# A change to a kernel

A Trainium2 kernel in Tile. Each change is traced through the code before it is run; then its result is given, and at the end why.

## The inputs

The reference program's inputs, by name, type and shape:

~~~text
x: float32 [4, 1024, 512]
ctx_1024: float32 [4, 2048, 512]
fside_BxSx1_0: float32 [4, 1024, 1]
L0_attn_wq_w: float32 [512, 512]
L0_attn_wq_b: float32 [512]
L0_attn_wk_w: float32 [512, 512]
L0_attn_wk_b: float32 [512]
L0_attn_wv_w: float32 [512, 512]
L0_attn_wv_b: float32 [512]
L0_attn_vq_w: float32 [512, 512]
L0_attn_vq_b: float32 [512]
L0_attn_vk_w: float32 [512, 512]
L0_attn_vk_b: float32 [512]
L0_attn_vv_w: float32 [512, 512]
L0_attn_vv_b: float32 [512]
L0_attn_wo_w: float32 [512, 512]
L0_attn_wo_b: float32 [512]
L0_xattn_weight: float32 [2048, 512, 2]
L0_xattn_bias: float32 [2048]
L0_ffn_ternary_weight: int32 [512, 512]
L0_ffn_bias: float32 [512]
L0_ffn_act_scale: float32 []
~~~

## The kernel

This version passes the check below.

~~~python
from contextlib import ExitStack
import concourse.bass as bass
import concourse.tile as tile
from concourse import mybir
from concourse._compat import with_exitstack
from concourse.masks import make_identity
F32 = mybir.dt.float32
AF = mybir.ActivationFunctionType
ALU = mybir.AluOpType
AX = mybir.AxisListType
PSUM = bass.MemoryType.PSUM
P = 128
B, S, D = 4, 1024, 512
NH, HD = 32, 16
NG = 8
FT = D // P
NT = S // P
VW = HD + 1
EPS = 1e-5
QB = 127.0
MAGIC = 12582912.0
FLT_MAX = 3.4028234663852886e38
@with_exitstack
def decoder_kernel(ctx: ExitStack, tc: tile.TileContext, a, out):
    nc = tc.nc
    outer = ctx.enter_context(tc.tile_pool(name="outer", bufs=1))
    ident = outer.tile([P, P], F32, tag="ident", name="ident")
    make_identity(nc, ident)
    eps = outer.tile([P, 1], F32, tag="eps", name="eps")
    nc.gpsimd.memset(eps, EPS)
    dram = ctx.enter_context(tc.tile_pool(name="dram", bufs=1, space=bass.MemoryType.DRAM))
    attn_d = [dram.tile([D, S], F32, tag=f"attn{b}", name=f"attn{b}") for b in range(B)]
    shared = ctx.enter_context(tc.tile_pool(name="shared", bufs=1))
    hand = Handed(tc, a, shared, attn_d, eps)
    with ExitStack() as attn:
        attention(attn, tc, a, attn_d, ident, shared, hand)
    with ExitStack() as rest:
        tail(rest, tc, a, out, ident, eps, hand)
class Handed:
    def __init__(self, tc, a, shared, attn_d, eps):
        self.eps = eps
        self.nc, self.a, self.shared, self.attn_d = tc.nc, a, shared, attn_d
        self.big, self.y, self.stats = {}, {}, {}
    def tokens(self, b, name):
        if b < 2:
            t = self.shared.tile([P, NT, NH * VW + 15], F32, tag="v_sb0", name=name)
            return t[:, :, 0:D]
        return self.shared.tile([P, NT, D], F32, tag="w_qk", name=name)
    def load_w_o(self):
        self.w_o = self.shared.tile([P, FT, D], F32, tag="w_v", name="w_o")
        self.b_o = self.shared.tile([P, D], F32, tag="b_o", name="b_o")
        self.nc.sync.dma_start(self.b_o, self.a["wo_b"].partition_broadcast(P))
        self.nc.sync.dma_start(self.w_o, self.a["wo_wT"].rearrange("(t p) f -> p t f", p=P))
    def load_attention(self, b, big):
        self.big[b] = big
        self.nc.sync.dma_start(
            big[:, 0 : FT * S].rearrange("p (t s) -> p t s", t=FT),
            self.attn_d[b].rearrange("(t p) s -> p t s", p=P),
        )
    def load_residual(self, b):
        nc = self.nc
        self.y[b] = self.tokens(b, f"y{b}")
        nc.sync.dma_start(self.y[b], self.a["x"][b].rearrange("(t p) f -> p t f", p=P))
        self.stats[b] = self.shared.tile([P, NT, 6], F32, tag=f"stats1_{b // 2}", name=f"stats1_{b}")
        if b % 2 == 0:
            for t in range(NT):
                nc.gpsimd.tensor_add(self.y[b][:, t, :], self.y[b][:, t, :], self.b_o)
    def means(self, stats, pool, name, t0=0, n=NT):
        mv = pool.tile([P, NT, 2], F32, tag="mv", name=f"mv{name}_{t0}")
        for t in range(t0, t0 + n):
            self.nc.vector.bn_aggr(mv[:, t, :], stats[:, t, :])
        return mv
    def deviations(self, mv, pool, name, t0=0, n=NT):
        nc = self.nc
        rstd = pool.tile([P, NT], F32, tag="rstd", name=f"rstd{name}_{t0}")
        nc.scalar.activation(rstd[:, t0 : t0 + n], mv[:, t0 : t0 + n, 1], AF.Sqrt, bias=self.eps, scale=1.0)
        nc.vector.reciprocal(rstd[:, t0 : t0 + n], rstd[:, t0 : t0 + n])
        return rstd
    def norm_stats(self, stats, pool, name):
        mv = self.means(stats, pool, name)
        return mv, self.deviations(mv, pool, name)
    def normalised(self, dst, src, mv, rstd, t):
        self.nc.vector.tensor_scalar(
            dst, src, mv[:, t, 0:1], rstd[:, t : t + 1], ALU.subtract, ALU.mult
        )
    def first_norm(self, b):
        x1 = self.big[b].rearrange("p (t s) -> p t s", t=NT)
        made = []
        def part(t0):
            if t0 == 0:
                made.extend(self.norm_stats(self.stats[b], self.shared, f"1_{b}"))
                self.nc.vector.tensor_copy(x1[:, :, 0], self.z0[:, b, :])
            for t in (t0, t0 + 1):
                self.normalised(x1[:, t, 1 : D + 1], self.y[b][:, t, :], *made, t)
        return x1, [lambda t0=t0: part(t0) for t0 in range(0, NT, 2)]
    def load_conv(self, m, pool):
        if m % 2 == 0:
            w = self.shared.tile([P, 6, S], F32, tag="qk3", name=f"w{m}")
        else:
            w = pool.tile([P, 6, S], F32, tag="w", name=f"w{m}")
        w = w.rearrange("p a s -> p (a s)").rearrange("p (i k o) -> p i k o", i=FT, k=3)
        for i in range(FT):
            self.nc.sync.dma_start(w[:, i, 0:2, :], self.a["conv_wT"][m % 4, i * P : (i + 1) * P, :, :])
        return w
    def sum_taps(self, w):
        for i in range(FT):
            self.nc.gpsimd.tensor_add(w[:, i, 2, :], w[:, i, 0, :], w[:, i, 1, :])
    def load_rest(self):
        nc, a, const = self.nc, self.a, self.shared
        self.z0 = const.tile([P, B, NT], F32, tag="z0", name="z0")
        nc.sync.dma_start(self.z0, a["fside"])
        self.b_c = const.tile([P, 16], F32, tag="b_c", name="b_c")
        nc.sync.dma_start(self.b_c, a["conv_b"])
        self.w_f = const.tile([P, FT, D], F32, tag="w_f", name="w_f")
        nc.gpsimd.dma_start(self.w_f, a["ternary_wT"].rearrange("(t p) f -> p t f", p=P))
        self.b_f = const.tile([P, D], F32, tag="b_f", name="b_f")
        nc.sync.dma_start(self.b_f, a["ffn_b"].partition_broadcast(P))
        self.magic = const.tile([P, 1], F32, tag="magic", name="magic")
        nc.gpsimd.memset(self.magic, MAGIC)
        self.sc = const.tile([P, 6], F32, tag="sc", name="sc")
        nc.sync.dma_start(self.sc[:, 0:1], a["act_scale"].partition_broadcast(P))
    def prepare_rest(self):
        nc = self.nc
        nc.gpsimd.tensor_scalar_add(self.w_f, self.w_f, -1.0)
        raw, scale, inv, ok, fin, tmp = (self.sc[:, i : i + 1] for i in range(6))
        nc.vector.tensor_tensor(ok, raw, raw, ALU.is_equal)
        nc.vector.tensor_scalar(fin, raw, FLT_MAX, None, ALU.is_le)
        nc.vector.tensor_mul(ok, ok, fin)
        nc.vector.tensor_scalar(tmp, raw, 1e-5, FLT_MAX, ALU.max, ALU.min)
        nc.vector.reciprocal(inv, tmp)
        nc.vector.tensor_mul(inv, inv, ok)
        nc.vector.tensor_mul(scale, tmp, ok)
        self.scale, self.inv = scale, inv
    def project(self, b, t, cols, pt, bias=False):
        nc = self.nc
        attn_t = self.big[b][:, 0 : FT * S].rearrange("p (t s) -> p t s", t=FT)
        for f in range(FT):
            nc.tensor.matmul(
                pt, attn_t[:, f, t * P : (t + 1) * P], self.w_o[:, f, cols], start=f == 0, stop=f == FT - 1
            )
        y = self.y[b]
        if bias:
            nc.vector.tensor_add(y[:, t, cols], y[:, t, cols], self.b_o[:, cols])
        nc.vector.tensor_add(y[:, t, cols], pt, y[:, t, cols])
        if cols.stop == D:
            nc.vector.bn_stats(self.stats[b][:, t, :], y[:, t, :])
def attention(ctx, tc, a, attn_d, ident, shared, hand):
    nc = tc.nc
    const = ctx.enter_context(tc.tile_pool(name="aconst", bufs=1))
    w_qk = shared.tile([P, 2 * FT, D], F32, tag="w_qk", name="w_qk")
    w_q, w_k = w_qk[:, 0:FT, :], w_qk[:, FT : 2 * FT, :]
    w_v = shared.tile([P, FT, D], F32, tag="w_v", name="w_v")
    b_q = const.tile([P, FT], F32, tag="b_q", name="b_q")
    b_k = const.tile([P, FT], F32, tag="b_k", name="b_k")
    b_v = const.tile([P, D], F32, tag="b_v", name="b_v")
    def big_slot(b, name):
        return shared.tile([P, NT * (D + 1)], F32, tag=f"big{b % 2}", name=name)
    def load_x(b):
        t = big_slot(b, f"xT{b}")[:, 0 : FT * S].rearrange("p (t s) -> p t s", t=FT)
        for f in range(FT):
            nc.sync.dma_start(t[:, f, :], a["xT"][b, f * P : (f + 1) * P, :])
        return t
    once = ctx.enter_context(tc.tile_pool(name="aonce", bufs=1))
    v_sb = []
    for i in range(2):
        t = (once if i else shared).tile([P, NT, NH * VW + 15], F32, tag=f"v_sb{i}", name=f"v_sb{i}")
        nc.gpsimd.memset(t, 1.0)
        v_sb.append(t)
    ones_row = once.tile([P, 1], F32, tag="ones_row", name="ones_row")
    nc.vector.tensor_reduce(
        ones_row, ident.rearrange("p (j r) -> p r j", j=4)[:, HD, :], AX.X, ALU.add
    )
    q_ts, k_ts, rbcs = [], [], []
    for n, pool in ((3, shared), (1, once)):
        t = pool.tile([P, 2 * n, S], F32, tag=f"qk{n}", name=f"qk{n}")
        for i in range(n):
            nc.gpsimd.memset(t[:, i, :], 0.0)
            q_ts.append(t[:, i, :])
            nc.vector.tensor_copy(t[:, n + i, :], ones_row.to_broadcast([P, S]))
            k_ts.append(t[:, n + i, :])
    for i in range(2):
        t = once.tile([P, S], F32, tag=f"rbc{i}", name=f"rbc{i}")
        nc.gpsimd.memset(t, 0.0)
        rbcs.append(t)
    packs = ctx.enter_context(tc.tile_pool(name="packs", bufs=1))
    small = ctx.enter_context(tc.tile_pool(name="asmall", bufs=2))
    dpool = ctx.enter_context(tc.tile_pool(name="rec_d", bufs=2, space=bass.MemoryType.DRAM))
    ctx.enter_context(tc.manual_schedule())
    setup = ExitStack()
    sp = setup.enter_context(tc.tile_pool(name="setup", bufs=2))
    xts = {}
    rows_of_v = big_slot(1, "rows_of_v")[:, 0 : 2 * FT * D].rearrange("p (t m) -> p t m", m=D)
    setup_ps = ExitStack()
    ps = setup_ps.enter_context(tc.tile_pool(name="setup_ps", bufs=8, space=PSUM))
    idle = sp.tile([P, P], F32, tag="idle", bufs=1, name="idle")
    nc.vector.memset(idle, 0.0)
    pt = ps.tile([P, P], F32, tag="ps", name="idle_ps")
    for n in range(10):
        nc.tensor.matmul(pt, idle, idle, start=True, stop=True)
    for which, (w, v, dst) in enumerate((("wq", "vq", b_q), ("wk", "vk", b_k), ("wv", "vv", None))):
        w_n = sp.tile([P, FT, D], F32, tag="w_n", name=f"w_n{which}")
        v_t = sp.tile([P, FT, D], F32, tag="v_t", name=f"v_t{which}")
        for m in range(FT):
            rows = slice(m * P, (m + 1) * P)
            nc.sync.dma_start(w_n[:, m, :], a[f"{w}_w"][rows, :])
            (nc.scalar if which == 0 else nc.sync).dma_start(v_t[:, m, :], a[f"{v}_wT"][rows, :])
        v_n = w_v if which == 2 else rows_of_v[:, which * FT : (which + 1) * FT, :]
        w_b = sp.tile([P, D], F32, tag="w_b", name=f"w_b{which}")
        v_b = sp.tile([P, FT], F32, tag="v_bc", name=f"v_b{which}")
        if dst is None:
            dst = sp.tile([P, FT], F32, tag="b_vc", bufs=1, name="b_vc")
        def bias(w=w, v=v, dst=dst, v_n=v_n, w_b=w_b, v_b=v_b):
            nc.sync.dma_start(v_n, a[f"{v}_w"].rearrange("(t p) m -> p t m", p=P))
            nc.sync.dma_start(w_b, a[f"{w}_b"].partition_broadcast(P))
            nc.sync.dma_start(v_b, a[f"{v}_bc"])
            nc.vector.tensor_mul(v_n, v_n, w_b.unsqueeze(1).to_broadcast([P, FT, D]))
            nc.vector.tensor_reduce(dst, v_n, AX.X, ALU.add)
            nc.vector.tensor_add(dst, dst, v_b)
        if which == 2:
            bias()
            b_d = dpool.tile([D], F32, tag="b_v", bufs=1, name="b_vd")
            nc.gpsimd.dma_start(b_d.rearrange("(t p) -> p t", p=P), dst)
            nc.gpsimd.dma_start(b_v, b_d.partition_broadcast(P))
            break
        if which == 1:
            xts[0] = load_x(0)
        bias()
        w_d = (w_q, w_k)[which]
        pts = [ps.tile([P, D], F32, tag="ps", name=f"fold{which}_{f}") for f in range(FT)]
        for m in range(FT):
            for f in range(FT):
                nc.tensor.matmul(
                    pts[f], w_n[:, m, f * P : (f + 1) * P], v_t[:, m, :], start=m == 0, stop=m == FT - 1
                )
        for f in range(FT):
            if f % 2:
                nc.scalar.copy(w_d[:, f, :], pts[f])
            else:
                nc.vector.tensor_copy(w_d[:, f, :], pts[f])
    setup_ps.close()
    ps_st = ctx.enter_context(tc.tile_pool(name="ps_st", bufs=4, space=PSUM))
    ps_nat = ctx.enter_context(tc.tile_pool(name="ps_nat", bufs=2, space=PSUM))
    units = [(b, g) for b in range(B) for g in range(NG)]
    NU = len(units)
    QW = 256
    HS = 32
    def to_quadrants(u, which, packed):
        dst = (q_ts, k_ts)[which][u % 4]
        for j in range(4):
            h = u % 2 * 4 + j
            nc.sync.dma_start(dst[32 * j : 32 * j + HD, :], packed[h * HD : (h + 1) * HD, :])
        if which == 0 and u >= 4:
            nc.sync.dma_start(dst[HD::32, :], dst[HD + 1 :: 32, :])
    late_rows = []
    def project(p, which, t0, n, packed):
        b, gg = divmod(p, 4)
        w, bias = ((w_q, b_q), (w_k, b_k))[which]
        cols = slice(t0, t0 + n)
        pt = ps_st.tile([P, QW], F32, tag="st", name=f"proj{p}_{which}_{t0}")
        for f in range(FT):
            nc.tensor.matmul(
                pt[:, 0:n], w[:, f, gg * P : (gg + 1) * P], xts[b][:, f, cols], start=f == 0, stop=f == FT - 1
            )
        nc.scalar.activation(packed[:, cols], pt[:, 0:n], AF.Identity, bias=bias[:, gg : gg + 1], scale=1.0)
        if t0 + n == S:
            to_quadrants(2 * p, which, packed)
            if which == 0 and p > 0:
                late_rows.append(lambda: to_quadrants(2 * p + 1, 0, packed))
            else:
                to_quadrants(2 * p + 1, which, packed)
    def fold_v(f, half):
        cols = slice(half * QW, half * QW + QW)
        pt = ps_st.tile([P, QW], F32, tag="st", name=f"fold2_{f}_{half}")
        for m in range(FT):
            nc.tensor.matmul(
                pt, w_n[:, m, f * P : (f + 1) * P], v_t[:, m, cols], start=m == 0, stop=m == FT - 1
            )
        nc.scalar.copy(w_v[:, f, cols], pt)
    def project_v(b, t, half):
        pt = ps_st.tile([P, QW], F32, tag="st", name=f"v{b}_{t}_{half}")
        cols = slice(half * QW, half * QW + QW)
        for f in range(FT):
            nc.tensor.matmul(
                pt, xts[b][:, f, t * P : (t + 1) * P], w_v[:, f, cols], start=f == 0, stop=f == FT - 1
            )
        nc.vector.tensor_add(
            v_sb[b % 2][:, t, 16 * half * VW : 16 * (half + 1) * VW].rearrange("p (c h) -> p c h", h=VW)[
                :, :, 0:HD
            ],
            pt.rearrange("p (c h) -> p c h", h=HD),
            b_v[:, cols].rearrange("p (c h) -> p c h", h=HD),
        )
    packed_of = {}
    def qk_pieces(p, which):
        def piece(t0, n):
            if t0 == 0:
                packed_of[p, which] = packs.tile(
                    [P, S], F32, tag=f"packed{which}", name=f"packed{p}_{which}"
                )
            project(p, which, t0, n, packed_of[p, which])
        parts = [(0, 192), (192, 192), (384, 192), (576, 192), (768, 128), (896, 128)]
        return [lambda part=part: piece(*part) for part in parts]
    def v_pieces(b, t):
        return [lambda half=half: project_v(b, t, half) for half in range(2)]
    def out_piece(b, t, half):
        pt = ps_st.tile([P, QW], F32, tag="st", name=f"po{b}_{t}_{half}")
        hand.project(b, t, slice(half * QW, half * QW + QW), pt)
    mxs, negs, o_sbs = {}, {}, {}
    def nat(u, i, pair, apart=False):
        qt, kh = divmod(i, 2)
        if i == 0 and pair == 0:
            mxs[u] = small.tile([P, NT, 4, 2], F32, tag="mx", name=f"mx{u}")
        if apart:
            pts = [ps_st.tile([P, 512], F32, tag="st", name=f"nats{u}_{i}_{pair}_{n}") for n in range(2)]
        else:
            pt = ps_nat.tile([P, 2, 512], F32, tag="nat", name=f"nat{u}_{i}_{pair}")
            pts = [pt[:, n, :] for n in range(2)]
        for n in range(2):
            r = 32 * (2 * pair + n)
            nc.tensor.matmul(
                pts[n],
                q_ts[u % 4][r : r + 32, qt * P : (qt + 1) * P],
                k_ts[u % 4][r : r + 32, kh * 512 : kh * 512 + 512],
                start=True,
                stop=True,
            )
        def reduce():
            if apart:
                for n in range(2):
                    j = 2 * pair + n
                    nc.vector.tensor_reduce(
                        mxs[u][:, qt, j, kh : kh + 1], pts[n], AX.X, ALU.max, negate=True
                    )
            else:
                nc.vector.tensor_reduce(
                    mxs[u][:, qt, 2 * pair : 2 * pair + 2, kh], pt, AX.X, ALU.max, negate=True
                )
            if i % 8 == 7 and pair == 1:
                half = i // 8
                ts = slice(4 * half, 4 * half + 4)
                negs[u, half] = small.tile([P, 4, 4], F32, tag=f"neg{half}", name=f"neg{u}_{half}")
                nc.vector.tensor_tensor(
                    negs[u, half].rearrange("p c t -> p t c"),
                    mxs[u][:, ts, :, 0],
                    mxs[u][:, ts, :, 1],
                    ALU.min,
                )
        return reduce
    def shift(u, half):
        pt = ps_st.tile([16, P], F32, tag="st", name=f"shift{u}_{half}")
        nc.tensor.transpose(pt, negs[u, half].rearrange("p c t -> p (c t)"), ident)
        rows = small.tile([16, P], F32, tag="rows", name=f"rows{u}_{half}")
        nc.vector.tensor_copy(rows, pt)
        for j in range(4):
            r = 32 * j + HD
            nc.sync.dma_start(
                q_ts[u % 4][r : r + 1, 512 * half : 512 * half + 512].rearrange("p (t q) -> p t q", t=4),
                rows[4 * j : 4 * j + 4, :],
            )
    ats = {}
    def scores(u, i, pair, wide=False):
        qq, kp = divmod(i, 4)
        made = []
        if wide:
            both = ps_nat.tile([P, 2, 512], F32, tag="nat", name=f"stw{u}_{i}_{pair}")
        for n in range(2):
            j = 2 * pair + n
            if wide:
                made.append((j, both[:, n, :]))
            else:
                made.append((j, ps_st.tile([P, 512], F32, tag="st", name=f"st{u}_{i}_{j}")))
        for k in range(2):
            kt = 2 * kp + k
            for j, st in made:
                r = 32 * j
                nc.tensor.matmul(
                    st[:, k * QW : k * QW + QW],
                    k_ts[u % 4][r : r + 32, kt * P : (kt + 1) * P],
                    q_ts[u % 4][r : r + 32, qq * QW : qq * QW + QW],
                    start=True,
                    stop=True,
                )
        def exponentials():
            for j, st in made:
                at = atp.tile([P, 512], F32, tag="at", name=f"at{u}_{i}_{j}")
                nc.scalar.activation(at, st, AF.Exp, scale=0.25)
                ats[u, i, j] = at
        return exponentials
    def weigh(u, i):
        b, g = units[u]
        qq, half = divmod(i, 2)
        av = ps_st.tile([P, QW], F32, tag="st", name=f"av{u}_{i}")
        for n in range(4):
            kt = 4 * half + n
            for j in range(4):
                c = 4 * g + j
                nc.tensor.matmul(
                    av[32 * j : 32 * j + 32, :],
                    v_sb[b % 2][:, kt, c * VW : c * VW + 32],
                    ats[u, 2 * i + n // 2, j][:, n % 2 * QW : n % 2 * QW + QW],
                    start=n == 0,
                    stop=n == 3,
                )
        if i == 0:
            o_sbs[u] = obuf.tile([P, S], F32, tag="o_sb", name=f"o_sb{u}")
        o = o_sbs[u][:, qq * QW : qq * QW + QW]
        if half == 0:
            nc.scalar.copy(o, av)
        else:
            nc.vector.tensor_add(o, av, o)
        if i == 7:
            stages.extend([lambda k=k: normalise(u, k) for k in range(4)])
    recs = {}
    def normalise(u, stage):
        b, g = units[u]
        o_sb, rbc = o_sbs[u], rbcs[u % 2]
        if stage == 0:
            den = small.tile([P, 32], F32, tag="den", name=f"den{u}")
            for j in range(4):
                nc.sync.dma_start(
                    den[32 * j : 32 * j + 32, :],
                    o_sb[32 * j + HD : 32 * j + HD + 1, :].rearrange("p (q r) -> p q r", r=32),
                )
            recs[u] = den
        elif stage == 1:
            rec = small.tile([P, 32], F32, tag="rec", name=f"rec{u}")
            nc.vector.reciprocal(rec, recs[u])
            rec_d = dpool.tile([4, S], F32, tag="rec_d", name=f"rec_d{u}")
            nc.sync.dma_start(rec_d.rearrange("j (q r) -> (j q) r", r=32), rec)
            recs[u] = rec_d
        elif stage == 2:
            for j in range(4):
                nc.sync.dma_start(
                    rbc[32 * j : 32 * j + HD, :], recs[u][j, :].partition_broadcast(HD)
                )
        else:
            o_n = onp.tile([P, 2, 512], F32, tag="o_n", name=f"o_n{u}")
            for half in range(2):
                cols = slice(512 * half, 512 * half + 512)
                nc.gpsimd.tensor_mul(
                    o_n[:, :, half * 256 : half * 256 + 256],
                    o_sb[:, cols].rearrange("p (s e) -> p e s", e=2),
                    rbc[:, cols].rearrange("p (s e) -> p e s", e=2),
                )
            for j in range(4):
                c = 4 * g + j
                for e in range(2):
                    r = c // 2 * 32 + e * HD
                    nc.sync.dma_start(
                        attn_d[c % 2 * 2 + b // 2][r : r + HD, b % 2 * 512 : b % 2 * 512 + 512],
                        o_n[32 * j : 32 * j + HD, e, :],
                    )
    weighing = []
    stages = []
    late_shift = []
    outs = [(0, t) for t in range(NT)] + [(2, t) for t in range(5)]
    out_pieces = [lambda b=b, t=t, half=half: out_piece(b, t, half) for b, t in outs for half in range(2)]
    folds = [lambda f=f, half=half: fold_v(f, half) for f in range(FT) for half in range(2)]
    for piece in qk_pieces(0, 0) + qk_pieces(0, 1) + folds[:5]:
        piece()
    for u in range(-1, NU):
        fill = []
        if (u + 3) % 2 == 0 and (u + 3) // 2 < NU // 2:
            fill += qk_pieces((u + 3) // 2, 0)
        elif u % 2 == 0 and u // 2 + 1 < NU // 2:
            fill += qk_pieces(u // 2 + 1, 1)
        if u == -1:
            fill = folds[5:] + fill
            fill += [piece for t in range(NT) for piece in v_pieces(0, t)]
        elif units[u][0] + 1 < B:
            fill += v_pieces(units[u][0] + 1, units[u][1])
        if u == -1:
            xts[1] = load_x(1)
        elif units[u][1] == 5 and units[u][0] + 2 < B:
            xts[units[u][0] + 2] = load_x(units[u][0] + 2)
        if u == -1 or u + 1 == NU:
            total, done = len(fill), 0
            for i in range(HS // 2):
                if u == -1:
                    after = [nat(0, i, 0), nat(0, i, 1, apart=True)]
                else:
                    after = [scores(u, i, i % 2), scores(u, i, 1 - i % 2, wide=True)]
                for work in after:
                    work()
                if i % 2 == 0 and weighing:
                    weigh(*weighing.pop(0))
                if u >= 0 and i % 2 == 1:
                    weighing.append((u, i // 2))
                if i == 1 and u >= 0:
                    hand.first_w = hand.load_conv(0, None)
                if i == 10 and u >= 0:
                    hand.sum_taps(hand.first_w)
                if i == 1 and late_shift:
                    shift(late_shift.pop(), 1)
                if i == 8 and u == -1:
                    shift(0, 0)
                if i in (2, 5, 8, 11) and stages:
                    stages.pop(0)()
                until = total * (i + 1) // (HS // 2)
                for piece in fill[done:until]:
                    piece()
                done = until
        else:
            for h in range(HS):
                i, half = divmod(h, 2)
                for work in (nat(u + 1, i, half), scores(u, i, 1 - half)):
                    work()
                if h % 4 == 1 and weighing:
                    weigh(*weighing.pop(0))
                if h == 2 and late_rows:
                    late_rows.pop()()
                if h % 4 == 3:
                    weighing.append((u, h // 4))
                    if h == 3:
                        shift(late_shift.pop(), 1)
                    elif h == 19:
                        shift(u + 1, 0)
                    if fill:
                        fill.pop(0)()
                    elif u > 24 or u == 24 and h > 24:
                        out_pieces.pop(0)()
                if h in (5, 9, 13, 20) and stages:
                    stages.pop(0)()
                if h == 5 and u == 24:
                    hand.load_w_o()
                    hand.load_attention(0, big_slot(0, "big0"))
                    hand.load_residual(0)
                    hand.load_rest()
                if h == 21 and u == 24:
                    hand.prepare_rest()
                if h == 5 and u == 29:
                    hand.load_attention(2, big_slot(1, "big2"))
                    hand.load_residual(2)
            assert not fill
        if u + 1 < NU:
            late_shift.append(u + 1)
        if u == -1:
            setup.close()
            atp = ctx.enter_context(tc.tile_pool(name="at", bufs=14))
            obuf = ctx.enter_context(tc.tile_pool(name="obuf", bufs=2))
            onp = ctx.enter_context(tc.tile_pool(name="onp", bufs=1))
    assert not out_pieces
    while weighing:
        weigh(*weighing.pop(0))
    stages.pop(0)()
    for part in hand.first_norm(0)[1]:
        part()
    while stages:
        stages.pop(0)()
def tail(ctx, tc, a, out, ident, eps, hand):
    nc = tc.nc
    bigs = ctx.enter_context(tc.tile_pool(name="bigs", bufs=1))
    wp = ctx.enter_context(tc.tile_pool(name="convw", bufs=1))
    fir = ctx.enter_context(tc.tile_pool(name="fir", bufs=2))
    stat = ctx.enter_context(tc.tile_pool(name="stat", bufs=2))
    cp = ctx.enter_context(tc.tile_pool(name="ctx", bufs=2))
    qp = ctx.enter_context(tc.tile_pool(name="quant", bufs=4))
    ps_c = ctx.enter_context(tc.tile_pool(name="ps_c", bufs=2, space=PSUM))
    ps_a = ctx.enter_context(tc.tile_pool(name="ps_a", bufs=2, space=PSUM))
    ps_o = ctx.enter_context(tc.tile_pool(name="ps_o", bufs=2, space=PSUM))
    ps_t = ctx.enter_context(tc.tile_pool(name="ps_t", bufs=2, space=PSUM))
    ctx.enter_context(tc.manual_schedule())
    b_f, scale, inv, b_c, magic = hand.b_f, hand.scale, hand.inv, hand.b_c, hand.magic
    now = 0
    later = []
    def after(steps, work):
        later.append((now + max(steps, 1), work))
    def step():
        nonlocal now
        now += 1
        due = [w for w in later if w[0] <= now]
        for w in due:
            later.remove(w)
        for w in due:
            w[1]()
    x1, firs = {}, {}
    def fir_parts(b):
        xf = fir.tile([P, 3, FT, 256], F32, tag="xf", name=f"xf{b}")
        pairs = x1[b][:, 0:FT, 0:D].rearrange("p t (m e) -> p t e m", e=2)
        shifted = x1[b][:, 0:FT, 1 : D + 1].rearrange("p t (m e) -> p t e m", e=2)
        nc.vector.tensor_tensor(xf[:, 0, :, :], pairs[:, :, 0, :], pairs[:, :, 1, :], ALU.subtract)
        nc.scalar.copy(xf[:, 2, :, :], pairs[:, :, 1, :])
        nc.vector.tensor_tensor(xf[:, 1, :, :], shifted[:, :, 1, :], pairs[:, :, 1, :], ALU.subtract)
        firs[b] = xf
    def project_out(b, tiles):
        for t in tiles:
            pt = ps_o.tile([P, D], F32, tag="o", name=f"po{b}_{t}")
            hand.project(b, t, slice(0, D), pt, bias=b % 2 == 1)
            step()
    def first_norm(b):
        x1[b], parts = hand.first_norm(b)
        parts.append(lambda: fir_parts(b))
        parts[0]()
        for n, part in zip((1, 2, 3, 4) if b == 1 else (1, 2, 2, 3), parts[1:]):
            after(n, part)
    ys2, stats2 = {}, {}
    us = {}
    order = [(n, t, b) for n, bs in enumerate(((0, 2), (1, 3))) for t in range(4) for b in bs]
    def load_ctx(k):
        if k < len(order):
            n, t, b = order[k]
            us[b, t] = cp.tile([P, 4, D], F32, tag="u", name=f"u{b}_{t}")
            nc.sync.dma_start(us[b, t], a["ctx"][b].rearrange("(g t p) s -> t p g s", g=4, p=P)[t])
    def gate(b, t, g, w):
        xf, u = firs[b], us[b, t]
        o = g * P
        pa = ps_a.tile([P, 256], F32, tag="a", name=f"pa{b}_{t}_{g}")
        pt = ps_c.tile([P, 2, 256], F32, tag="c", name=f"pc{b}_{t}_{g}")
        for dst, tap in ((pt[:, 0, :], 0), (pt[:, 1, :], 1), (pa, 2)):
            for i in range(FT):
                nc.tensor.matmul(dst, w[:, i, tap, o : o + P], xf[:, tap, i, :], start=i == 0, stop=i == FT - 1)
        ug = u[:, g, :].rearrange("p (m e) -> p e m", e=2)
        nc.vector.tensor_add(ug, pt, ug)
        nc.vector.tensor_add(ug, pa.unsqueeze(1).to_broadcast([P, 2, 256]), ug)
        nc.scalar.activation(
            u[:, g, :],
            u[:, g, :],
            AF.Tanh if g == 2 else AF.Sigmoid,
            bias=b_c[:, 4 * g + t : 4 * g + t + 1],
            scale=1.0,
        )
    def combine(b, t, k):
        u, y = us[b, t], ys2[b]
        ig, og, gg, fg = (u[:, i, :] for i in range(4))
        nc.gpsimd.tensor_mul(gg, ig, gg)
        nc.gpsimd.tensor_mul(fg, fg, x1[b][:, 4 + t, 0:D])
        nc.gpsimd.tensor_add(fg, fg, gg)
        def second():
            nc.scalar.activation(ig, fg, AF.Tanh)
            nc.gpsimd.tensor_add(y[:, 4 + t, :], fg, x1[b][:, 4 + t, 1 : D + 1])
            nc.gpsimd.tensor_mul(og, og, ig)
            nc.gpsimd.tensor_add(y[:, t, :], og, x1[b][:, t, 1 : D + 1])
            load_ctx(k + 2)
        def third():
            nc.vector.bn_stats(stats2[b][:, 4 + t, :], y[:, 4 + t, :])
            nc.vector.bn_stats(stats2[b][:, t, :], y[:, t, :])
        after(1, second)
        after(3, third)
    def second_norm(b, ahead=False):
        y = ys2[b]
        mv, rstd = hand.norm_stats(stats2[b], stat, f"2_{b}")
        def two(t):
            for tt in (t, t + 1):
                hand.normalised(y[:, tt, :], y[:, tt, :], mv, rstd, tt)
        two(0)
        for t in range(2, NT, 2):
            after(t // 2, lambda t=t: two(t))
        if ahead:
            quantise(b, 0)
            quantise(b, 1)
    xqs, xq_ts, stats3 = {}, {}, {}
    def quantise(b, t):
        x2 = ys2[b][:, t, :]
        xq = qp.tile([P, D], F32, tag="xq", name=f"xq{b}_{t}")
        nc.scalar.activation(xq, x2, AF.Identity, bias=magic, scale=inv)
        nc.vector.tensor_scalar(xq, xq, MAGIC, QB, ALU.subtract, ALU.min)
        nc.vector.tensor_scalar(xq, xq, -QB, scale, ALU.max, ALU.mult)
        xqs[b, t] = xq
    def turn(b, t):
        tr = ps_t.tile([P, FT, P], F32, tag="t", name=f"tr{b}_{t}")
        for f in range(FT):
            nc.tensor.transpose(tr[:, f, :], xqs[b, t][:, f * P : (f + 1) * P], ident)
        xq_t = qp.tile([P, FT, P], F32, tag="xq_t", name=f"xq_t{b}_{t}")
        nc.scalar.copy(xq_t, tr)
        xq_ts[b, t] = xq_t
    def feed(b, t):
        pt = ps_o.tile([P, D], F32, tag="o", name=f"pf{b}_{t}")
        for f in range(FT):
            nc.tensor.matmul(pt, xq_ts[b, t][:, f, :], hand.w_f[:, f, :], start=f == 0, stop=f == FT - 1)
        return pt
    def residual(b, t, pt):
        x2 = ys2[b][:, t, :]
        nc.vector.tensor_add(x2, pt, x2)
        nc.vector.bn_stats(stats3[b][:, t, :], x2)
    def third_norm(b, t0, n, spread):
        y = ys2[b]
        mv = hand.means(stats3[b], stat, f"3_{b}", t0, n)
        def finish(ts):
            for t in ts:
                hand.normalised(y[:, t, :], y[:, t, :], mv, rstds[b, t0], t)
                nc.sync.dma_start(out[b, t * P : (t + 1) * P, :], y[:, t, :])
        def deviations():
            rstds[b, t0] = hand.deviations(mv, stat, f"3_{b}", t0, n)
            if not spread:
                finish(range(t0, t0 + n))
        if not spread:
            deviations()
            return
        after(1, deviations)
        for m in range(n // 2):
            after(2 + m, lambda ts=(t0 + 2 * m, t0 + 2 * m + 1): finish(ts))
    def ff_bias(b, t):
        x2 = ys2[b][:, t, :]
        nc.vector.tensor_add(x2, x2, b_f)
    rstds = {}
    def feed_forward(batches):
        tiles = [(b, t) for b in batches for t in range(NT)]
        for b in batches:
            stats3[b] = stat.tile([P, NT, 6], F32, tag="stats3", name=f"stats3_{b}")
        turn(*tiles[0])
        quantise(*tiles[2])
        for k, (b, t) in enumerate(tiles):
            if k + 1 < len(tiles):
                turn(*tiles[k + 1])
            pt = feed(b, t)
            if k + 3 < len(tiles):
                quantise(*tiles[k + 3])
            ff_bias(b, t)
            residual(b, t, pt)
            end = len(tiles) - k
            group = {3: 2, 2: 1, 1: 1}.get(end, 4 if t % 4 == 3 else 0)
            if group:
                third_norm(b, t + 1 - group, group, end > 3)
            step()
    w_next = hand.first_w
    x1[0] = hand.big[0].rearrange("p (t s) -> p t s", t=NT)
    load_ctx(0)
    load_ctx(1)
    big1 = bigs.tile([P, NT * (D + 1)], F32, tag="big", name="big1")
    project_out(2, (5,))
    fir_parts(0)
    project_out(2, (6, 7))
    hand.load_attention(1, big1)
    first_norm(2)
    k = 0
    for n, batches in enumerate(((0, 2), (1, 3))):
        if n:
            for b in batches:
                if b == 3:
                    after(2, lambda: first_norm(1))
                project_out(b, range(NT))
            first_norm(3)
        for b in batches:
            ys2[b] = hand.tokens(b, f"y2_{b}")
            stats2[b] = stat.tile([P, NT, 6], F32, tag="stats2", name=f"stats2_{b}")
        for t in range(4):
            w = w_next
            for b in batches:
                for g in range(4):
                    gate(b, t, g, w)
                    if g == 3:
                        combine(b, t, k)
                        if t == 3 and b == batches[0]:
                            after(3, lambda b=b: second_norm(b, True))
                    if b == batches[0] and g == 0 and (n, t) != (1, 3):
                        w_next = hand.load_conv(4 * n + t + 1, wp)
                        after(3, lambda w=w_next: hand.sum_taps(w))
                    step()
                k += 1
        after(3, lambda b=batches[1]: second_norm(b))
        if n == 0:
            after(1, lambda: hand.load_attention(3, hand.shared.tile([P, NT * (D + 1)], F32, tag="big0", name="big3")))
            after(11, lambda: hand.load_residual(1))
            after(18, lambda: hand.load_residual(3))
        feed_forward(batches)
    while later:
        step()
def kernel(**inputs):
    import numpy as np
    import concourse.bacc as bacc
    from concourse.bass_utils import run_bass_kernel_spmd
    def at(name):
        return np.asarray(inputs[name])
    laid = {
        "x": at("x"),
        "xT": at("x").transpose(0, 2, 1),
        "ctx": at("ctx_1024"),
        "fside": at("fside_BxSx1_0").reshape(B, NT, P).transpose(2, 0, 1),
        "wo_wT": at("L0_attn_wo_w").T,
        "wo_b": at("L0_attn_wo_b"),
        "conv_wT": at("L0_xattn_weight").reshape(4, FT, P, D, 2).transpose(1, 3, 4, 0, 2).reshape(FT, D, 2, 4 * P),
        "conv_b": at("L0_xattn_bias").reshape(16, P).T,
        "ternary_wT": at("L0_ffn_ternary_weight").T,
        "ffn_b": at("L0_ffn_bias"),
        "act_scale": at("L0_ffn_act_scale").reshape(1),
    }
    for n in "qkv":
        laid[f"w{n}_w"] = at(f"L0_attn_w{n}_w")
        laid[f"w{n}_b"] = at(f"L0_attn_w{n}_b")
        laid[f"v{n}_wT"] = at(f"L0_attn_v{n}_w").T
        laid[f"v{n}_w"] = at(f"L0_attn_v{n}_w")
        laid[f"v{n}_bc"] = at(f"L0_attn_v{n}_b").reshape(FT, P).T
    nc = bacc.Bacc("TRN2", target_bir_lowering=False, num_devices=1)
    arrays, aps = {}, {}
    for name, v in laid.items():
        v = np.ascontiguousarray(v)
        arrays[f"in_{name}"] = v
        aps[name] = nc.dram_tensor(f"in_{name}", v.shape, mybir.dt.from_np(v.dtype), kind="ExternalInput").ap()
    out = nc.dram_tensor("out", (B, S, D), F32, kind="ExternalOutput").ap()
    with tile.TileContext(nc) as tc:
        decoder_kernel(tc, aps, out)
    r = run_bass_kernel_spmd(nc, [arrays], core_ids=[0])
    return r.results[0]["out"]
~~~

## The check

Each version is built for the chip and then run in the instruction-level simulator with its race detector on. The run must end, and the outputs must be finite and agree with the reference within bounds. A version can fail by a data race, a semaphore race, a deadlock, NaN or inf, wrong values, a read of memory that it has not written, or a refusal by the build. The simulator fills memory that was never written with NaN and refuses most reads of bytes that still belong to an earlier tile. Tile gives a tile its slot at its first write; tiles of one tag take their slots in the order in which the code first writes them, while other ready work may be reordered; a deadlock over slots is found when the kernel is built.

## Change 1, to the kernel above

~~~diff
--- before.py
+++ after.py
@@ -178,6 +178,11 @@
             q_ts.append(t[:, i, :])
             nc.vector.tensor_copy(t[:, n + i, :], ones_row.to_broadcast([P, S]))
             k_ts.append(t[:, n + i, :])
+    negs = []
+    for i in range(2):
+        t = once.tile([P, 32], F32, tag=f"neg{i}", name=f"neg{i}")
+        nc.gpsimd.memset(t, 0.0)
+        negs.append(t)
     for i in range(2):
         t = once.tile([P, S], F32, tag=f"rbc{i}", name=f"rbc{i}")
         nc.gpsimd.memset(t, 0.0)
@@ -298,14 +303,14 @@
                     [P, S], F32, tag=f"packed{which}", name=f"packed{p}_{which}"
                 )
             project(p, which, t0, n, packed_of[p, which])
-        parts = [(0, 192), (192, 192), (384, 192), (576, 192), (768, 128), (896, 128)]
+        parts = [(0, 176), (176, 176), (352, 176), (528, 176), (704, 160), (864, 160)]
         return [lambda part=part: piece(*part) for part in parts]
     def v_pieces(b, t):
         return [lambda half=half: project_v(b, t, half) for half in range(2)]
     def out_piece(b, t, half):
         pt = ps_st.tile([P, QW], F32, tag="st", name=f"po{b}_{t}_{half}")
         hand.project(b, t, slice(half * QW, half * QW + QW), pt)
-    mxs, negs, o_sbs = {}, {}, {}
+    mxs, turned, o_sbs = {}, {}, {}
     def nat(u, i, pair, apart=False):
         qt, kh = divmod(i, 2)
         if i == 0 and pair == 0:
@@ -338,24 +343,28 @@
             if i % 8 == 7 and pair == 1:
                 half = i // 8
                 ts = slice(4 * half, 4 * half + 4)
-                negs[u, half] = small.tile([P, 4, 4], F32, tag=f"neg{half}", name=f"neg{u}_{half}")
                 nc.vector.tensor_tensor(
-                    negs[u, half].rearrange("p c t -> p t c"),
+                    negs[half][:, 0:16].rearrange("p (c t) -> p t c", t=4),
                     mxs[u][:, ts, :, 0],
                     mxs[u][:, ts, :, 1],
                     ALU.min,
                 )
+                turned[u, half] = small.tile([P, 32], F32, tag=f"turned{half}", name=f"turned{u}_{half}")
+                nc.vector.transpose(turned[u, half], negs[half])
         return reduce
-    def shift(u, half):
-        pt = ps_st.tile([16, P], F32, tag="st", name=f"shift{u}_{half}")
-        nc.tensor.transpose(pt, negs[u, half].rearrange("p c t -> p (c t)"), ident)
-        rows = small.tile([16, P], F32, tag="rows", name=f"rows{u}_{half}")
-        nc.vector.tensor_copy(rows, pt)
+    rows_d = {}
+    def shift(u, half, first):
+        if first:
+            rows_d[u, half] = dpool.tile([4, 32, 32], F32, tag=f"rows_d{half}", name=f"rows_d{u}_{half}")
+            nc.sync.dma_start(rows_d[u, half].rearrange("i c r -> (i c) r"), turned[u, half])
+            return
         for j in range(4):
             r = 32 * j + HD
             nc.sync.dma_start(
-                q_ts[u % 4][r : r + 1, 512 * half : 512 * half + 512].rearrange("p (t q) -> p t q", t=4),
-                rows[4 * j : 4 * j + 4, :],
+                q_ts[u % 4][r : r + 1, 512 * half : 512 * half + 512].rearrange(
+                    "p (t i r) -> p t i r", t=4, i=4
+                ),
+                rows_d[u, half][:, 4 * j : 4 * j + 4, :].rearrange("i t r -> t i r"),
             )
     ats = {}
     def scores(u, i, pair, wide=False):
@@ -452,7 +461,6 @@
                     )
     weighing = []
     stages = []
-    late_shift = []
     outs = [(0, t) for t in range(NT)] + [(2, t) for t in range(5)]
     out_pieces = [lambda b=b, t=t, half=half: out_piece(b, t, half) for b, t in outs for half in range(2)]
     folds = [lambda f=f, half=half: fold_v(f, half) for f in range(FT) for half in range(2)]
@@ -490,10 +498,10 @@
                     hand.first_w = hand.load_conv(0, None)
                 if i == 10 and u >= 0:
                     hand.sum_taps(hand.first_w)
-                if i == 1 and late_shift:
-                    shift(late_shift.pop(), 1)
-                if i == 8 and u == -1:
-                    shift(0, 0)
+                if i < 2 and u >= 0:
+                    shift(u, 1, i == 0)
+                if i in (8, 10) and u == -1:
+                    shift(0, 0, i == 8)
                 if i in (2, 5, 8, 11) and stages:
                     stages.pop(0)()
                 until = total * (i + 1) // (HS // 2)
@@ -507,14 +515,14 @@
                     work()
                 if h % 4 == 1 and weighing:
                     weigh(*weighing.pop(0))
+                if h in (1, 3):
+                    shift(u, 1, h == 1)
+                if h in (17, 19):
+                    shift(u + 1, 0, h == 17)
                 if h == 2 and late_rows:
                     late_rows.pop()()
                 if h % 4 == 3:
                     weighing.append((u, h // 4))
-                    if h == 3:
-                        shift(late_shift.pop(), 1)
-                    elif h == 19:
-                        shift(u + 1, 0)
                     if fill:
                         fill.pop(0)()
                     elif u > 24 or u == 24 and h > 24:
@@ -532,8 +540,6 @@
                     hand.load_attention(2, big_slot(1, "big2"))
                     hand.load_residual(2)
             assert not fill
-        if u + 1 < NU:
-            late_shift.append(u + 1)
         if u == -1:
             setup.close()
             atp = ctx.enter_context(tc.tile_pool(name="at", bufs=14))
@@ -601,12 +607,14 @@
             n, t, b = order[k]
             us[b, t] = cp.tile([P, 4, D], F32, tag="u", name=f"u{b}_{t}")
             nc.sync.dma_start(us[b, t], a["ctx"][b].rearrange("(g t p) s -> t p g s", g=4, p=P)[t])
-    def gate(b, t, g, w):
+    def gate(b, t, g, w, between=None):
         xf, u = firs[b], us[b, t]
         o = g * P
         pa = ps_a.tile([P, 256], F32, tag="a", name=f"pa{b}_{t}_{g}")
         pt = ps_c.tile([P, 2, 256], F32, tag="c", name=f"pc{b}_{t}_{g}")
         for dst, tap in ((pt[:, 0, :], 0), (pt[:, 1, :], 1), (pa, 2)):
+            if tap == 1 and between:
+                between()
             for i in range(FT):
                 nc.tensor.matmul(dst, w[:, i, tap, o : o + P], xf[:, tap, i, :], start=i == 0, stop=i == FT - 1)
         ug = u[:, g, :].rearrange("p (m e) -> p e m", e=2)
@@ -619,7 +627,7 @@
             bias=b_c[:, 4 * g + t : 4 * g + t + 1],
             scale=1.0,
         )
-    def combine(b, t, k):
+    def combine(b, t, k, last):
         u, y = us[b, t], ys2[b]
         ig, og, gg, fg = (u[:, i, :] for i in range(4))
         nc.gpsimd.tensor_mul(gg, ig, gg)
@@ -634,20 +642,25 @@
         def third():
             nc.vector.bn_stats(stats2[b][:, 4 + t, :], y[:, 4 + t, :])
             nc.vector.bn_stats(stats2[b][:, t, :], y[:, t, :])
-        after(1, second)
-        after(3, third)
-    def second_norm(b, ahead=False):
+        after(2 if last else 1, second)
+        after(4 if last else 3, third)
+    def second_norm(b, ahead):
         y = ys2[b]
-        mv, rstd = hand.norm_stats(stats2[b], stat, f"2_{b}")
+        mv = hand.means(stats2[b], stat, f"2_{b}")
+        made = []
         def two(t):
+            if t == 0:
+                made.append(hand.deviations(mv, stat, f"2_{b}"))
             for tt in (t, t + 1):
-                hand.normalised(y[:, tt, :], y[:, tt, :], mv, rstd, tt)
-        two(0)
-        for t in range(2, NT, 2):
-            after(t // 2, lambda t=t: two(t))
+                hand.normalised(y[:, tt, :], y[:, tt, :], mv, made[0], tt)
         if ahead:
+            two(0)
             quantise(b, 0)
             quantise(b, 1)
+        else:
+            after(1, lambda: two(0))
+        for t in range(2, NT, 2):
+            after(t // 2 + (not ahead), lambda t=t: two(t))
     xqs, xq_ts, stats3 = {}, {}, {}
     def quantise(b, t):
         x2 = ys2[b][:, t, :]
@@ -686,9 +699,9 @@
         if not spread:
             deviations()
             return
-        after(1, deviations)
+        after(2, deviations)
         for m in range(n // 2):
-            after(2 + m, lambda ts=(t0 + 2 * m, t0 + 2 * m + 1): finish(ts))
+            after(3 + m, lambda ts=(t0 + 2 * m, t0 + 2 * m + 1): finish(ts))
     def ff_bias(b, t):
         x2 = ys2[b][:, t, :]
         nc.vector.tensor_add(x2, x2, b_f)
@@ -697,10 +710,9 @@
         tiles = [(b, t) for b in batches for t in range(NT)]
         for b in batches:
             stats3[b] = stat.tile([P, NT, 6], F32, tag="stats3", name=f"stats3_{b}")
-        turn(*tiles[0])
         quantise(*tiles[2])
         for k, (b, t) in enumerate(tiles):
-            if k + 1 < len(tiles):
+            if 0 < k < len(tiles) - 1:
                 turn(*tiles[k + 1])
             pt = feed(b, t)
             if k + 3 < len(tiles):
@@ -737,9 +749,10 @@
             w = w_next
             for b in batches:
                 for g in range(4):
-                    gate(b, t, g, w)
+                    last = (b, t, g) == (batches[1], 3, 3)
+                    gate(b, t, g, w, (lambda: [turn(batches[0], tt) for tt in (0, 1)]) if last else None)
                     if g == 3:
-                        combine(b, t, k)
+                        combine(b, t, k, last)
                         if t == 3 and b == batches[0]:
                             after(3, lambda b=b: second_norm(b, True))
                     if b == batches[0] and g == 0 and (n, t) != (1, 3):
@@ -747,7 +760,7 @@
                         after(3, lambda w=w_next: hand.sum_taps(w))
                     step()
                 k += 1
-        after(3, lambda b=batches[1]: second_norm(b))
+        after(4, lambda b=batches[1]: second_norm(b, False))
         if n == 0:
             after(1, lambda: hand.load_attention(3, hand.shared.tile([P, NT * (D + 1)], F32, tag="big0", name="big3")))
             after(11, lambda: hand.load_residual(1))
~~~

### Trace

1. The diff, in order.
   - `negs` becomes two `once` tiles [128,32] F32, zeroed by GpSimd.
   - The q/k pieces become 4×176 + 2×160 columns.
   - `negs[u, half]` gives way to `negs[half]` plus a VectorE transpose into `turned`, tags `turned0/1`.
   - `shift` gains a store to the DRAM tile `rows_d` and a read back. The PSUM tile and `rows` go.
   - `late_shift` goes. The calls move to i 0/1, i 8/10, h 1/3 and h 17/19.
   - `gate` gains `between`.
   - `combine`'s delays grow by one for the last tile.
   - `second_norm` is split, and its second call moves to `after(4)`.
   - `third_norm`'s spread delays become 2 and 3 + m.
   - `feed_forward` turns tiles 0 and 1 early, inside the last gate.

2. Pieces. 4·176 = 704, then 864 and 1024, so `t0 + n == S` holds on the sixth part. The widest, 176, fits the 256-column PSUM tile. Closed.

3. Is the new layout right? The minimum writes column 4c + t with c = head and t = query tile. The Trainium skill's VectorE page says the transpose works on independent 32×32 blocks, so `turned[32i + col, r] = negs[32i + r, col]`. The store makes `rows_d[i, col, r]`. The read of columns 4j..4j+3 as (t, i, r) lands at 512·half + 128t + 32i + r, which is the query index. Columns 16..31 were zeroed by the memset before the transpose reads them. Input and output are both SBUF, fp32, [128,32]. Source [4,4,32] against destination [1,4,4,32] has equal counts, and the destination differs only by a leading one. Values are correct.

4. Are the shifts in time?
   - Half 0 of unit u+1 is complete at h = 15; store at 17, read at 19. The first `scores(u+1, 0)` comes in the next trip.
   - Half 1 of unit u ends at h = 31 of the previous trip; store at 1, read at 3, while columns from 512 on are first used at i = 8.
   - Trip −1: `nat(0,7,1)` at i = 7, store at 8, read at 10. Trip 31: i = 0 and 1.
   - `late_rows` at h = 2 writes another `q_ts` slot (u+3 modulo 4 against u modulo 4).

   Two buffers per tag are enough for `turned`, since each is read one or two half-steps after its write. Tile tracks the DRAM tile. Space shrinks by the removed `rows` (2×512 B) and `neg` tiles, against 256 B + 512 B added.

5. Early turns. Let N be `now` at gate (batches[0], t = 3, g = 3). `second_norm(b, True)` is due at N+3, behind the matching `third`, and fires after gate g = 1 of the second batch. It quantises tiles 0 and 1. The last gate has `now` = N+4, so both `xq` tiles exist. The two transposes use the two `ps_t` banks, not the gate's bank, between closed accumulation groups. In `feed_forward`, k = 1 turns tile 2 and k = 14 turns tile 15. Nothing is turned twice or missed.

6. Second batch's norm. Let M = N+5 be `now` when `feed_forward` starts. `combine(last)` gives `second` at N+6 = M+1 and `third` at N+8 = M+3. `second_norm` is due at M+4, `two(0)` at M+5, then M+6, M+7, M+8. `quantise(b1, 0)` runs in body k = 5, whose `now` is M+5, after the step that ran `two(0)`. Ordered.

7. Do `stat`'s two `mv` slots suffice? Group (b0,0..3) lives from M+3 to M+7 and `second_norm` from M+4 to M+8. The k = 7 body comes after the M+7 step, so two are live. At k = 11 a group lives until M+15. The k = 13 tile is finished at once, and k = 14 asks for one while the k = 11 tile is still live. At most two are live, so it fits if a freed slot can be taken in any order. Strict rotation would block. This remains a possibility only.

8. Does the extra step in `third_norm` meet anything due at a fixed time? Before `feed_forward`, with `now` = M and n = 0, the kernel runs `after(11, lambda: hand.load_residual(1))`, due at M+11. It calls `self.tokens(b, ...)`, which for b = 1 takes `tag="v_sb0"` in `shared`, bufs = 1. `ys2[0] = hand.tokens(b, f"y2_{b}")` holds that same slot.

9. Last users of `y2_0`. Body k = 7 has b = 0, t = 7, `now` = M+7, end = 9 and group = 4, so `third_norm(0, 4, 4, True)`. Deviations are due at M+9. `after(3 + m, ...)` gives `finish` of tiles 4, 5 at M+10 and of tiles 6, 7 at M+11. With the old delays they were M+9 and M+10, both ahead of M+11.

10. Who goes first at M+11? `due = [w for w in later if w[0] <= now]` keeps list order. `load_residual(1)` was appended at M, the `finish` at M+7, so the load is emitted first. Its `nc.sync.dma_start(self.y[b], ...)` is the first write of tile `y1` and needs `y2_0` released. That release needs `normalised(y[:, 6..7, :])` and `nc.sync.dma_start(out[...], y[:, t, :])` for t = 6, 7, all emitted later.

11. Can the order be undone? The tail runs under `tc.manual_schedule()`, so the written order stands. Both DMAs go through the sync engine: the load waits at the head for a slot that only the out DMAs behind it can free. The cycle is closed and does not depend on timing. `load_residual(3)` at M+18 comes after the second batch's last `finish`, spread group M+15 and immediate groups through k = 15, so that one is safe.

12. Forecast. The attention changes and the early turns hold. The `mv` slots of step 7 are only a possible fault. The `v_sb0` slot cycle at M+11 is certain in the written order and is found over slots at build time, before any value is computed. A deadlock is expected.

Verdict before the run: it deadlocks (chance of passing: 6 in 100).

### Result

The version deadlocked.

~~~text
DeadlockException: Deadlock detected!
Tile y1_23870 (needed by I-23871, InstDMACopy from kernel.py::63) is waiting for a slot of tag 'v_sb0' of pool 'shared' (bufs=1); all of that tag's slots are held by y2_0_22888.
Tile po1_2_24012 (needed by I-24013, InstMatmult from kernel.py::138) is waiting for a slot of tag 'o' of pool 'ps_o' (bufs=2); all of that tag's slots are held by po1_0_23993, po1_1_24001.
If the tiles on a line above must be live at the same time, raise bufs= for their tag or give some of them another tag.
  line 803, in kernel: with tile.TileContext(nc) as tc:
~~~

## Trying a fix

Steps 8 to 11 found this. `y1` waits for tag `v_sb0` in pool `shared` (bufs=1), held by `y2_0`. The `ps_o` line is its consequence: `po1_0` and `po1_1` await additions into `y1`, so `po1_2` gets no slot. The load must follow `y2_0`'s last output.

~~~diff
--- before.py
+++ after.py
@@ -764,5 +764,5 @@
         if n == 0:
             after(1, lambda: hand.load_attention(3, hand.shared.tile([P, NT * (D + 1)], F32, tag="big0", name="big3")))
-            after(11, lambda: hand.load_residual(1))
+            after(12, lambda: hand.load_residual(1))
             after(18, lambda: hand.load_residual(3))
         feed_forward(batches)
~~~

At M+12 the load is emitted after both `finish` calls of M+10 and M+11, so no release of `y2_0` lies behind it. Projection of batch 1 starts only at M+16, so `y1` is still loaded first. `load_residual(3)` stays at M+18, past the M+15 finish. The `mv` slots hold at most two live tiles. What remains is a race or wrong value in the new transposed shift path, which the build stop kept from running; that weighs little. Chance of passing: 88 in 100.

The patched version passed the check.

The pass confirms that moving the load one step is enough, and that two `mv` slots suffice. It covers the new shift path in the simulator only; the patched version was not run on a chip. The patch cures the fault. It gives up one step of the load's lead over batch 1's projection and keeps the whole change. Restoring `third_norm`'s old spread delays is another place to mend, at the cost of that part.

## Why change 1 failed

The rule, from `tc.manual_schedule()` and the build's message: where each engine keeps its written order and the tag has a single slot (bufs=1), a use of the old tile must not stand behind the new tile's first write on the same queue, nor behind other work that waits for that write. Before the change a whole step separated the last finish from the load, so the order of entries in `due` never had to decide between them.

On a chip. The build stops while the instructions are being ordered, so no program exists and nothing reaches a chip.

The trace in hindsight. The forecast was right. Steps 8 to 11 decided it, and they hold: at the tie the load stands first in the list.

Step 7's doubt about two `mv` slots is settled by the pass: the patched version keeps two, and its build found no deadlock. The attention changes and early turns also remain in it, so its pass covers them in the simulator.

To carry over. When a manually scheduled kernel's delays are lengthened, recompute the step of the last use of every tile whose slot is taken again, first of all those of single-slot tags, against each load due at a fixed step. At a tie, read the list order and check whether both DMAs share a queue.
